# A change to a kernel

A Trainium2 kernel in raw Bass. Each change is traced through the code before it is run; then its result is given, and at the end why.

## The inputs

From the reference program:

~~~python
kernel_name = 'mk_hybrid_d4_jaxref_r8_c849c6'
~~~

The reference program's inputs, by name, type and shape:

~~~text
L0_attn_a_x: float32 [2, 1024, 128]
L0_attn_a_Wq: float32 [128, 128]
L0_attn_a_bq: float32 [128]
L0_attn_a_Wk: float32 [128, 128]
L0_attn_a_bk: float32 [128]
L0_attn_a_Wv: float32 [128, 128]
L0_attn_a_bv: float32 [128]
L0_attn_a_Wo: float32 [128, 128]
L0_attn_a_bo: float32 [128]
L0_attn_b_Wq: float32 [128, 128]
L0_attn_b_Wk: float32 [128, 32]
L0_attn_b_Wv: float32 [128, 32]
L0_attn_b_Wo: float32 [128, 128]
L0_ffn_w1: float32 [128, 512]
L0_ffn_b1: float32 [512]
L0_ffn_w2: float32 [512, 128]
L0_ffn_b2: float32 [128]
L1_attn_a_ln1_w: float32 [128]
L1_attn_a_ln1_b: float32 [128]
L1_attn_a_conv_w: float32 [128, 1, 4]
L1_attn_a_conv_b: float32 [128]
L1_attn_a_qk_w: float32 [128, 128]
L1_attn_a_v_w: float32 [128, 128]
L1_attn_a_g_w: float32 [128, 128]
L1_attn_a_g_b: float32 [128]
L1_attn_a_o_w: float32 [128, 128]
L1_attn_a_onorm_w: float32 [128]
L1_attn_a_onorm_b: float32 [128]
L1_attn_a_gamma_attn: float32 [16, 1, 1]
L1_attn_a_ln2_w: float32 [128]
L1_attn_a_ln2_b: float32 [128]
L1_attn_a_gate_w: float32 [512, 128]
L1_attn_a_up_w: float32 [512, 128]
L1_attn_a_down_w: float32 [128, 512]
L1_attn_a_gamma1: float32 [128]
L1_attn_a_gamma2: float32 [128]
L1_attn_b_Wq: float32 [128, 128]
L1_attn_b_bq: float32 [128]
L1_attn_b_Wk: float32 [128, 128]
L1_attn_b_bk: float32 [128]
L1_attn_b_Wv: float32 [128, 128]
L1_attn_b_bv: float32 [128]
L1_attn_b_Wo: float32 [128, 128]
L1_attn_b_bo: float32 [128]
L1_ffn_wqkv: float32 [2, 128, 1536]
L1_ffn_q_scale: float32 [2, 64]
L1_ffn_k_scale: float32 [2, 64]
L1_ffn_wo: float32 [2, 512, 128]
L1_ffn_ln_g: float32 [2, 128]
L1_ffn_ln_b: float32 [2, 128]
L1_ffn_w1: float32 [2, 128, 682]
L1_ffn_b1: float32 [2, 682]
L1_ffn_w2: float32 [2, 341, 128]
L1_ffn_b2: float32 [2, 128]
L2_attn_a_Wq: float32 [128, 128]
L2_attn_a_bq: float32 [128]
L2_attn_a_Wk: float32 [128, 128]
L2_attn_a_bk: float32 [128]
L2_attn_a_Wv: float32 [128, 128]
L2_attn_a_bv: float32 [128]
L2_attn_a_Wo: float32 [128, 128]
L2_attn_a_bo: float32 [128]
L2_attn_b_ln_g: float32 [128]
L2_attn_b_ln_b: float32 [128]
L2_attn_b_sq_w: float32 [128, 128]
L2_attn_b_sq_b: float32 [128]
L2_attn_b_srw_w: float32 [128, 128]
L2_attn_b_srw_b: float32 [128]
L2_attn_b_res_scale: float32 [1]
L2_attn_b_in_proj_w: float32 [128, 512]
L2_attn_b_conv_w: float32 [256, 4]
L2_attn_b_conv_b: float32 [256]
L2_attn_b_x_proj_w: float32 [256, 40]
L2_attn_b_dt_w: float32 [8, 256]
L2_attn_b_dt_b: float32 [256]
L2_attn_b_A_log: float32 [256, 16]
L2_attn_b_D: float32 [256]
L2_attn_b_out_proj_w: float32 [256, 128]
L2_ffn_W_fc: float32 [512, 128]
L2_ffn_ln_w: float32 [512]
L2_ffn_ln_b: float32 [512]
L2_ffn_W_proj: float32 [128, 512]
L3_attn_a_Wq: float32 [8, 128, 128]
L3_attn_a_bq: float32 [8, 128]
L3_attn_a_Wk: float32 [8, 128, 128]
L3_attn_a_bk: float32 [8, 128]
L3_attn_a_Wv: float32 [8, 128, 128]
L3_attn_a_bv: float32 [8, 128]
L3_attn_a_Wo: float32 [8, 128, 128]
L3_attn_a_bo: float32 [8, 128]
L3_attn_a_g1: float32 [8, 128]
L3_attn_a_be1: float32 [8, 128]
L3_attn_a_g2: float32 [8, 128]
L3_attn_a_be2: float32 [8, 128]
L3_attn_a_W1: float32 [8, 128, 512]
L3_attn_a_c1: float32 [8, 512]
L3_attn_a_W2: float32 [8, 512, 128]
L3_attn_a_c2: float32 [8, 128]
L3_attn_a_gf: float32 [128]
L3_attn_a_bef: float32 [128]
L3_attn_b_theta_log: float32 [64]
L3_attn_b_nu_log: float32 [64]
L3_attn_b_gamma_log: float32 [64]
L3_attn_b_B_re: float32 [64, 128]
L3_attn_b_B_im: float32 [64, 128]
L3_attn_b_C_re: float32 [128, 64]
L3_attn_b_C_im: float32 [128, 64]
L3_attn_b_D: float32 [128]
L3_ffn_ln1_scale: float32 [128]
L3_ffn_ln1_shift: float32 [128]
L3_ffn_wq: float32 [128, 128]
L3_ffn_wk: float32 [128, 128]
L3_ffn_wv: float32 [128, 128]
L3_ffn_wo: float32 [128, 128]
L3_ffn_bo: float32 [128]
L3_ffn_ln2_scale: float32 [128]
L3_ffn_ln2_shift: float32 [128]
L3_ffn_gate_w: float32 [128, 8]
L3_ffn_w1: float32 [8, 128, 256]
L3_ffn_w2: float32 [8, 128, 256]
L3_ffn_w3: float32 [8, 256, 128]
~~~

## The kernel

This version passes the check below. Parts that the changes do not touch are left out, as marked.

~~~python
import numpy as np
import concourse.bass as bass
from concourse import mybir
from contextlib import ExitStack
F32 = mybir.dt.float32
BF16 = mybir.dt.bfloat16
I32 = mybir.dt.int32
ACT = mybir.ActivationFunctionType
ALU = mybir.AluOpType
AX = mybir.AxisListType
PLAN = ["L0a", "L0f", "L0b", "L0f", "L1a", "L1f0", "L1f1", "L1b", "L1f0", "L1f1", "L2a", "L2f", "L2m", "L2f",
        "L3a0", "L3a1", "L3a2", "L3a3", "L3a4", "L3a5", "L3a6", "L3a7", "L3f", "L3l", "L3f"]
# ... lines 13 to 52 left out
    row = HEADS_KV % 8
# ... lines 54 to 119 left out
        two = lambda v: np.concatenate([v, v])[:, None]
# ... lines 121 to 177 left out
        two = lambda n: np.concatenate([i[p + n], i[p + n]])[:, None]
# ... lines 179 to 186 left out
    at, where = 0, {}
# ... lines 188 to 198 left out
        self.flags, self.name, self.line, self.at = flags, name, None, {}
    def up(self, key=None, by=1):
        self.line = self.flags.line_of(self.name)
        self.line[1] += by
        self.at[key] = self.newest()
        return (self.line[0], by)
    def also(self, key):
        self.at[key] = self.newest()
    def on(self, key):
        return (None, 0) if COUNTING[0] else self.at[key]
# ... lines 209 to 212 left out
class Flags:
    def __init__(self, nc, ctx):
        self.nc, self.ctx, self.all, self.lines, self.engine = nc, ctx, {}, {}, None
# ... lines 216 to 224 left out
    def restart(self):
        for line in self.lines.values():
# ... lines 227 to 235 left out
    def wait_ge(self, sem, value):
        if self.seen.get(id(sem), 0) < value:
            self.seen[id(sem)] = value
            self.e.wait_ge(sem, value)
# ... lines 240 to 307 left out
def program(nc, plan, wall, half, pad, xin, out):
    where, _ = places(plan)
    ctx = ExitStack()
    with ctx:
# ... lines 312 to 324 left out
        PS = ctx.enter_context(nc.psum_tensor("PS", [128, 4096], F32))
        F = Flags(nc, ctx)
# ... lines 327 to 332 left out
        def bank(k, n=512):
# ... lines 334 to 1203 left out
            for c in (0, 2):
                w.wait_ge(*F.ln_out.on(((s, 1), c)))
                e.tensor_copy(HP[:, c // 2, 3:515], h[:, cs(c)]).then_inc(*F.conv_in_dve.up((s, c)))
            for b in range(2):
                o = xc[:, 1024 * b:1024 * b + 1024]
                w.wait_ge(*F.conv_in_act.on((s, 2 * b + 1)))
                w.wait_ge(*F.conv_in_dve.on((s, 2 * b)))
                e.tensor_scalar(o, HP[:, b, 3:1027], W("cw")[:, 3:4], W("conv_b"), ALU.mult, ALU.add).then_inc(*F.dve_step.up())
                for j in range(3):
                    w.wait_ge(*F.dve_step.newest())
                    t = stt(e, o, HP[:, b, j:j + 1024], W("cw")[:, j:j + 1], o, ALU.mult, ALU.add)
                    t.then_inc(*(F.dve_step.up() if j < 2 else F.conv_out.up((s, b))))
            for c in ALL:
                w.wait_ge(*F.conv_norm.on((s, c)))
                e.tensor_scalar(SM[:, 64 * c:64 * c + 64], bank(c, 64), 1e-24, None, ALU.max).then_inc(*F.conv_norm_max.up((s, c)))
            rsqrt_dve(e, w, s, SM[:, 0:256], slot(0, 256), slot(1, 256))
            w.wait_ge(*F.rsqrt_root.on(s))
            for c in ALL:
                stacked(e, w, SM[:, 64 * c:64 * c + 64], slot(4 + c)).then_inc(*F.conv_parts.up((s, c)))
            for c in ALL:
                d = KPAD[:, c // 2, 1 + 512 * (c % 2):513 + 512 * (c % 2)]
                w.wait_ge(*F.conv_wide.on((s, c)))
                w.wait_ge(*F.conv_k.on((s, c)))
                e.tensor_tensor(d, d, bank(c), ALU.mult).then_inc(*F.conv_k_unit.up((s, c)))
            for b in range(2):
                t_ = slice(1024 * b, 1024 * b + 1024)
                if b == 0:
                    w.wait_ge(*F.conv_gate.on((s, 1)))
                    w.wait_ge(*F.conv_v_copied.on((s, 1)))
                    e.tensor_tensor(s1[:, t_], v[:, t_], g[:, t_], ALU.mult).then_inc(*F.dve_step.up())
                    w.wait_ge(*F.dve_step.newest())
                    e.tensor_tensor(s1[:, t_], s1[:, t_], dec, ALU.mult).then_inc(*F.conv_decayed.up((s, 0)))
                w.wait_ge(*F.conv_decayed1.on(s) if b else F.conv_decayed.on((s, 0)))
                w.wait_ge(*F.conv_k_unit.on((s, 2 * b + 1)))
                e.tensor_tensor(v[:, t_], KPAD[:, b, 0:1024], W("rot"), ALU.add).then_inc(*F.dve_step.up())
                w.wait_ge(*F.dve_step.newest())
                e.tensor_tensor(s1[:, t_], s1[:, t_], v[:, t_], ALU.mult).then_inc(*F.dve_step.up())
                w.wait_ge(*F.dve_step.newest())
                e.tensor_tensor_scan(v[:, t_], C("ONE")[:, 0:1].to_broadcast([128, 1024]), s1[:, t_], 0.0, ALU.mult, ALU.add).then_inc(*F.dve_step.up())
                w.wait_ge(*F.dve_step.newest())
                w.wait_ge(*F.conv_rdecay.on(s))
                e.tensor_tensor(v[:, t_], v[:, t_], rdec, ALU.mult).then_inc(*F.dve_step.up())
                w.wait_ge(*F.dve_step.newest())
                e.tensor_tensor(v[:, t_], v[:, t_], KPAD[:, b, 1:1025], ALU.mult).then_inc(*F.conv_mixed.up((s, b)))
            drain(ln_dve(e, w, (s, 2), ALL, LA))
            for c in ALL:
                w.wait_ge(*F.ln_out.on(((s, 2), c)))
                stt(e, x1[:, cs(c)], h[:, cs(c)], W("gamma1"), n[:, cs(c)], ALU.mult, ALU.add).then_inc(*F.conv_x1.up((s, c)))
            drain(ln_dve(e, w, (s, 3), ALL, LA))
            def add(e, w, c, p):
                stt(e, x1[:, cs(c)], p, W("gamma2"), x1[:, cs(c)], ALU.mult, ALU.add).then_inc(*F.conv_x2.up((s, c)))
            drain(glu_dve(e, w, s, None, 4, LATE, add))
        def l1a_pool(e, w, s, W):
            v, g, dec, s1, x1 = big(6), big(7), big(8)[:, 0:1024], big(9), big(10)
            w.wait_ge(*x_ready(s - 1, 3))
            e.memset(HP[:, :, 0:3], 0.0)
            e.memset(KPAD[:, :, 0:1], 0.0)
            e.memset(dec[:, 0:1], 1.0).then_inc(*F.conv_zero.up(s))
            for k in (1, 2, 3):
                if k == 2:
                    w.wait_ge(*F.conv_gate.on((s, 3)))
                    w.wait_ge(*F.conv_v_copied.on((s, 3)))
                    w.wait_ge(*F.conv_decay.on(s))
                    e.tensor_tensor(s1[:, 1024:2048], v[:, 1024:2048], g[:, 1024:2048], ALU.mult).then_inc(*F.pool_step.up())
                    w.wait_ge(*F.pool_step.newest())
                    e.tensor_tensor(s1[:, 1024:2048], s1[:, 1024:2048], dec, ALU.mult).then_inc(*F.conv_decayed1.up(s))
                drain(ln_pool(e, w, (s, k), ALL))
            for c in ALL:
                w.wait_ge(*F.conv_x2.on((s, c)))
                e.tensor_tensor(X[:, cs(c)], X[:, cs(c)], x1[:, cs(c)], ALU.add).then_inc(*x_done[c].up(s))
        QH = big(2, 2).rearrange("p (r z t) -> p r z t", r=4, z=2)
        KH = big(4, 2).rearrange("p (r z t) -> p r z t", r=4, z=2)
        VH = big(6, 2).rearrange("p (t n) -> p t n", t=8)
        KB = big(8)[:, 0:256].rearrange("p (r t) -> p r t", r=4)
        VB = big(8)[:, 256:768]
        PW = [big(9)[:, 256 * i:256 * i + 256].rearrange("p (g t) -> p g t", g=2) for i in range(4)]
        PTR = [big(9)[:, 1024 + 256 * i:1280 + 256 * i].rearrange("p (g t) -> p g t", g=2) for i in range(3)]
        PARTS = [AR[:, 22528 + 512 * i:23040 + 512 * i] for i in range(2)]
        OB = AR[:, 23552:25600].rearrange("p (r t) -> p r t", r=4)
        RN = SM[:, 128:256]
# ... lines 1284 to 1290 stand in the diff
            first, second = [], []
            if c < 4:
                keys, queries = {0: 0, 1: 1, 2: 2, 3: 3}, {5: 4, 6: 5, 8: 6, 9: 7}
                for j in [x[n] for x in (keys, queries) if n in x]:
                    first += [("a", c, j)]
                    second += [("b", c, j)]
                for j, at in enumerate((1, 2, 3, 4, 6, 7, 9, 10)):
                    if n == at:
                        second = [("norm", c, j)] + second
                if n == 10:
                    first += [("turn", c, 0)]
                wide = 11 if c else 12
                if n in (wide, wide + 1):
                    first += [("wide", c, 2 * (n - wide))]
                    second += [("wide", c, 2 * (n - wide) + 1)]
                second += [("v", c, j) for j, at in enumerate((7, 10, 14, 15) if c else (7, 10, 11, 11)) if n == at]
            if 2 <= c <= 4:
                if n == 4:
                    first += [("wo", c - 2, 0)]
                if n == 13:
                    second += [("ln", c - 2, 0)]
            if 3 <= c <= 5 and n == 0:
                first += [("back", c - 3, 0)]
            return first, second
        def l1f_banks():
            items = [x for u in SLOTS for part in l1f_dense(u) for x in part if x[0] not in ("norm", "ln", "back")]
            return deal((5, 6, 7), items)
        def unit(u):
            c, n = u // 16, u % 16
            return c, n // 4, n % 4
        def shift_act(e, w, k, src, ready, c):
            w.wait_ge(*ready(c))
            copy(e, big(1)[0:64, cs(c)], src[0:64, cs(c)]).then_inc(*F.half_copied.up((k, c)))
        def shift_dve(e, w, k, src, ready, c):
            h, first = big(1), 512 * c + (1 if c % 2 == 0 else 0)
            w.wait_ge(*ready(c))
            if c % 2 == 0:
                e.memset(h[64:128, 512 * c:512 * c + 1], 0.0)
            e.tensor_copy(h[64:128, first:512 * c + 512], src[64:128, first - 1:512 * c + 511]).then_inc(*F.half_shifted.up((k, c)))
        def l1f_x(s):
            return (lambda c: F.ln_out.on((s, c))) if plan[s] == "L1f0" else (lambda c: F.geglu_x.on((s - 1, c)))
        def score_at(u):
            return bank(u % 2, 256).rearrange("p (g t) -> p g t", g=2)
        TURNED = bank(2, 256).rearrange("p (g t) -> p g t", g=2)
        def l1f_pe(e, w, s, W):
            h, at = big(1), l1f_banks()
            shifted = lambda c: [F.half_copied.on(((s, 1), c)), F.half_shifted.on(((s, 1), c))]
            norm = {c: ln_pe(e, w, (s, 1), h, shifted, [c], {c: 4}, {c: 4}, {c: 12 + (c + 1) % 2}) for c in ALL}
            def wo(c, k):
                w.wait_ge(*F.win_o.on((s, c, 3)))
                w.wait_ge(*free[k])
                mm(e, bank(k), *[(W("wo")[:, ts_(r)], OB[:, r, :]) for r in range(4)]).then_inc(*F.win_wo.up((s, c)))
                free[k] = F.win_x1.on((s, c))
            def dense(items):
                for x in items:
                    name, c, j = x
                    if name in ("a", "b"):
                        r, z = ITEMS[j]
                        k, turn = at[x], name == "b"
                        if j == 0:
                            w.wait_ge(*F.half_copied.on(((s, 0), c)))
                            w.wait_ge(*F.half_shifted.on(((s, 0), c)))
                        w.wait_ge(*free[k])
                        t = mm(e, bank(k), (W(PROJ[z][1 if turn else 0])[:, ts_(r)], h[:, cs(c)]))
                        if turn:
                            t.then_inc(*F.head_mm_turned.up((s, c, j)))
                            free[k] = F.head_sin.on((s, c, j))
                        else:
                            t.then_inc(*F.head_mm.up((s, c, j)))
                            free[k] = F.head_cos.on((s, c, j))
                    if name == "norm":
                        g = 32 * ITEMS[j][1] + 2 * ITEMS[j][0]
                        w.wait_ge(*F.head_squared.on((s, c, j)))
                        if j % 4 == 0:
                            w.wait_ge(*free[4])
                        for i in range(4):
                            t = mm(e, bank(4)[:, 8 * i + g:8 * i + g + 2], (slot(j % 4)[:, ts_(i)], C("BLK64C")))
                        t.then_inc(*F.head_norm.up((s, c, j)))
                        free[4] = F.head_norm_max.on((s, c, ITEMS[j][1]))
                    if name == "v":
                        k = at[x]
                        w.wait_ge(*free[k])
                        mm(e, bank(k), (h[:, ts_(4 * c + j)], W("v"))).then_inc(*F.head_v.up((s, c, j)))
                        free[k] = F.head_v_copied.on((s, c, j))
                    if name == "turn":
                        k = at[x]
                        w.wait_ge(*F.head_parts.on((s, c)))
                        w.wait_ge(*free[k])
                        turned(e, bank(k), PARTS[c % 2], 8).then_inc(*F.head_turned.up((s, c)))
                        free[k] = F.head_rows.on((s, c))
                    if name == "wide":
                        k = at[x]
                        w.wait_ge(*F.head_rows.on((s, c)))
                        w.wait_ge(*free[k])
                        mm(e, bank(k), (H["EXP64"][:, ts_(j)], turned_rows(PARTS[c % 2], 8))).then_inc(*F.head_wide.up((s, c, j)))
                        free[k] = F.head_k.on((s, c, j))
                    if name == "wo":
                        wo(c, at[x])
                    if name == "ln":
                        next(norm[c])
                    if name == "back":
                        drain(norm[c])
            def scores(u, g):
                c, r, i = unit(u)
                z, sv, top, P = c % 2, score_at(u), c % 2 == 0 and i == 0, slice(64 * g, 64 * g + 64)
                q, k = QH[P, r, z, ts_(i)], KH[P, r, z, :]
                e.matmul(sv[:, g, :], H["I"], H["BAND0" if top else "BAND"], start=True, stop=False)
                e.matmul(sv[0:64, g, 0:64], q[:, 0:64], k[:, 128 * i:128 * i + 64], start=False, stop=top)
                if not top:
                    e.matmul(sv[0:64, g, 64:128], q[:, 0:64], k[:, 128 * i - 64:128 * i] if i else KB[P, r, :], start=False, stop=True)
                return e.matmul(sv[64:128, g, :], q[:, 64:128], k[:, ts_(i)], start=False, stop=True)
            def values(u, part):
                c, r, i = unit(u)
                tb, tile = PTR[u % 3], 4 * (c % 2) + i
                for g in range(2):
                    d, o = slice(128 * r + 64 * g, 128 * r + 64 * g + 64), bank(3)[64 * g:64 * g + 64, ts_(i)]
                    if part == "low":
                        t = e.matmul(o[:, 0:64], VH[0:64, tile, d], tb[0:64, g, 0:64], start=True, stop=(tile == 0))
                    if part == "odd":
                        t = e.matmul(o[:, 64:128], VH[:, tile, d], tb[:, g, 64:128], start=True, stop=True)
                    if part == "up":
                        t = e.matmul(o[:, 0:64], VH[64:128, tile - 1, d] if i else VB[64:128, d], tb[64:128, g, 0:64], start=False, stop=True)
                return t
            for u in SLOTS:
                first, second = l1f_dense(u)
                if 0 <= u < 64:
                    c, r, i = unit(u)
                    if i == 0 and r == 0:
                        w.wait_ge(*F.head_k.on((s, c, 3)))
                        w.wait_ge(*F.head_sum.on((s, c, 7)))
                        w.wait_ge(*F.head_v_copied.on((s, c, 3)))
                        if c % 2:
# ... lines 1423 to 1444 stand in the diff
                if 0 <= u - 2 < 64:
                    pw, pv = PW[(u - 2) % 4], TURNED
                    w.wait_ge(*F.win_p.on((s, u - 2)))
                    w.wait_ge(*(F.win_pt.on((s, u - 3)) if u >= 3 else free[2]))
                    for g in range(2):
                        t = e.transpose(pv[:, g, :], pw[:, g, :], C("I"))
                    t.then_inc(*F.win_turned.up((s, u - 2)))
                dense(second)
            free[0], free[1], free[2] = F.win_exp.on((s, 62)), F.win_exp.on((s, 63)), F.win_pt.on((s, 63))
            wo(3, 5)
            glu = glu_pe(e, w, s, h, normal((s, 1)), W("w1")[:, 384:768], W("w1")[:, 0:384], W("w2"), 3, GLU7, lambda c: F.geglu_x.on((s, c)))
            next(glu)
            next(norm[3])
            next(glu)
            drain(norm[3])
            drain(glu)
        def l1f_act(e, w, s, W):
            h, x1, at = big(1), big(10), l1f_banks()
            norm = {c: ln_act(e, w, (s, 1), h, [c], {c: 4}, {c: 4}, W("lg"), W("lb"), {c: 12 + (c + 1) % 2}) for c in ALL}
            added = lambda c: F.win_x1.on((s, c))
            for c in ALL:
                shift_act(e, w, (s, 0), big(0), l1f_x(s), c)
            for u in SLOTS:
                first, second = l1f_dense(u)
                if 0 <= u < 64:
                    c, r, i = unit(u)
                    nm, pw, sv = NM[u % 8], PW[u % 4], score_at(u)
                    rq = RN[:, 64 * (c % 2) + 8 * i + 2 * r:64 * (c % 2) + 8 * i + 2 * r + 2]
                    w.wait_ge(*F.win_bias.on((s, u)))
                    if u >= 4:
                        w.wait_ge(*F.win_turned.on((s, u - 4)))
# ... lines 1476 to 1484 stand in the diff
                for x in first + second:
                    name, c, j = x
                    if name == "a":
                        if 8 * c + j >= 4:
                            w.wait_ge(*F.head_norm.on((s, c, j - 4) if j >= 4 else (s, c - 1, j + 4)))
                        w.wait_ge(*F.head_mm.on((s, c, j)))
                        e.activation(slot(j % 4), bank(at[x]), ACT.Square).then_inc(*F.head_squared.up((s, c, j)))
                    if name == "v":
                        w.wait_ge(*F.head_v.on((s, c, j)))
                        if c >= 2 and j == 3:
                            w.wait_ge(*F.head_tail.on((s, c - 1 if c % 2 == 0 else c - 2)))
                        copy(e, VH[:, 4 * (c % 2) + j, :], bank(at[x])).then_inc(*F.head_v_copied.up((s, c, j)))
                    if name == "turn":
                        w.wait_ge(*F.head_turned.on((s, c)))
                        copy(e, turned_rows(PARTS[c % 2], 8), bank(at[x])[0:24, :]).then_inc(*F.head_rows.up((s, c)))
                    if name == "back":
                        drain(norm[c])
                c, n = u // 16 + 1, u % 16
                if 2 <= c <= 4 and n == 5:
                    shift_act(e, w, (s, 1), x1, added, c - 2)
                if 2 <= c <= 4 and n == 15:
                    next(norm[c - 2])
                    next(norm[c - 2])
            shift_act(e, w, (s, 1), x1, added, 3)
            glu = glu_act(e, w, s, ACT.Gelu, W("b1")[:, 3:6], 3, GLU7)
            next(norm[3])
            next(glu)
            next(norm[3])
            next(glu)
            drain(norm[3])
            drain(glu)
        def l1f_dve(e, w, s, W):
            x, h, x1, at = big(0), big(1), big(10), l1f_banks()
            norm = {c: ln_dve(e, w, (s, 1), [c], {c: 4}) for c in ALL}
            added = lambda c: F.win_x1.on((s, c))
            roots = {}
            for c in ALL:
                shift_dve(e, w, (s, 0), x, l1f_x(s), c)
            def x1_add(c, k):
                w.wait_ge(*F.win_wo.on((s, c)))
                e.tensor_tensor(x1[:, cs(c)], bank(k), x[:, cs(c)], ALU.add).then_inc(*F.win_x1.up((s, c)))
                shift_dve(e, w, (s, 1), x1, added, c)
            for u in SLOTS:
                if 0 <= u < 64:
                    c, r, i = unit(u)
                    nm, rq = NM[u % 8], RN[:, 64 * (c % 2) + 8 * i + 2 * r:64 * (c % 2) + 8 * i + 2 * r + 2]
                    w.wait_ge(*F.win_score.on((s, u)))
                    w.wait_ge(*F.head_root.on((s, c, 0)))
                    e.tensor_reduce(nm[:, 0:2], score_at(u), AX.X, ALU.max, negate=True).then_inc(*F.dve_step.up())
                    w.wait_ge(*F.dve_step.newest())
                    e.tensor_tensor(nm[:, 2:4], nm[:, 0:2], rq, ALU.mult).then_inc(*F.win_bias.up((s, u)))
                if 0 <= u - 1 < 64:
                    nm = NM[(u - 1) % 8]
                    w.wait_ge(*F.win_exp.on((s, u - 1)))
                    e.reciprocal(nm[:, 4:6], nm[:, 4:6]).then_inc(*F.win_recip.up((s, u - 1)))
                first, second = l1f_dense(u - 1) if u > -16 else ([], [])
                for x_ in first + second:
                    name, c, j = x_
                    if name in ("a", "b"):
                        r, z = ITEMS[j]
                        _, _, s1, s2, tc, tsn, dst = PROJ[z]
                        pos = cs(c % 2)
                        if name == "a":
                            w.wait_ge(*F.head_squared.on((s, c, j)))
                            stt(e, dst[:, r, c % 2, :], bank(at[x_]), W(s1), W(tc)[:, pos], ALU.mult, ALU.mult).then_inc(*F.head_cos.up((s, c, j)))
                        else:
                            if 8 * c + j >= 4:
                                w.wait_ge(*F.head_sum.on((s, c, j - 4) if j >= 4 else (s, c - 1, j + 4)))
                            w.wait_ge(*F.head_mm_turned.on((s, c, j)))
                            stt(e, slot(4 + j % 4), bank(at[x_]), W(s2), W(tsn)[:, pos], ALU.mult, ALU.mult).then_inc(*F.head_sin.up((s, c, j)))
                    if name == "norm" and j in (3, 7):
                        z = ITEMS[j][1]
                        rn = RN[:, 64 * (c % 2) + 32 * z:64 * (c % 2) + 32 * z + 32]
                        w.wait_ge(*F.head_norm.on((s, c, j)))
                        e.tensor_scalar(rn, bank(4)[:, 32 * z:32 * z + 32], 1e-24, None, ALU.max).then_inc(*F.head_norm_max.up((s, c, z)))
                        w.wait_ge(*F.head_norm_max.on((s, c, z)))
                        roots[c, z] = root_steps(e, w, rn, SV[:, 64:96], SV[:, 96:128], (s, c, z))
                        next(roots[c, z])
                    if name == "wide":
                        d = KH[:, j, c % 2, :]
# ... lines 1565 to 1571 left out
                if 0 <= u - 2 < 64:
                    if u >= 5:
                        w.wait_ge(*F.win_pv.on((s, u - 5)))
                    w.wait_ge(*F.win_turned.on((s, u - 2)))
                    e.tensor_copy(PTR[(u - 2) % 3], TURNED).then_inc(*F.win_pt.up((s, u - 2)))
# ... lines 1577 to 1591 left out
        def l1f_pool(e, w, s, W):
            for u in SLOTS:
# ... lines 1594 to 1606 left out
                if u in (1, 33):
# ... lines 1608 to 1610 left out
                    if c == 2:
                        w.wait_ge(*F.win_pv.on((s, 28)))
# ... lines 1613 to 2511 left out
~~~

## The check

Each version is built for the chip and then run in the instruction-level simulator with its race detector on. The run must end, and the outputs must be finite and agree with the reference within bounds. A version can fail by a data race, a semaphore race, a deadlock, NaN or inf, wrong values, a read of memory that it has not written, or a refusal by the build. The simulator fills memory that was never written with NaN and refuses most reads of bytes that still belong to an earlier tile. The race detector takes semaphore waits and drains, with what follows from them, as order. Queue order serves between TensorE's matmuls and transposes, except in the row-tile case below; on another engine it does not order a compute instruction's write after an earlier compute instruction's read, whatever the distance. It also counts as data races, when nothing orders them, two engines on one PSUM bank and 32-partition quadrant, reads included; two matmuls from different row tiles of one tiling mode into one bank and quadrant; and two Pool instructions in which different Q7 cores both read or both write the same 16 partitions, the cores being counted from each operand's start partition. A wait on an engine's compute instruction covers its earlier compute instructions. Most reads of SBUF or PSUM bytes last written under another tensor's name are refused, padding included.

## Change 1, to the kernel above

~~~diff
--- before.py
+++ after.py
@@ -1284,7 +1284,7 @@
         NM = [SM[:, 8 + 8 * i:14 + 8 * i] for i in range(8)]
         PROJ = [("q", "qs", "sq", "sqs", "tqc", "tqs", QH), ("k", "ks", "sk", "sks", "tkc", "tks", KH)]
         ITEMS = [(r, z) for z in (1, 0) for r in range(4)]
-        SLOTS = range(-16, 67)
+        SLOTS = range(-16, 68)
         GLU7 = [6, 7, 5, 0, 1, 2, 3]
         def l1f_dense(slot_):
             c, n = slot_ // 16 + 1, slot_ % 16
@@ -1423,22 +1423,24 @@
                             w.wait_ge(*F.head_tail.on((s, c)))
                     w.wait_ge(*(free[u] if u < 2 else F.win_exp.on((s, u - 2))))
                     scores(u, 0).then_inc(*F.win_score_one.up((s, u)))
-                if 0 <= u - 3 < 64:
-                    c, r, i = unit(u - 3)
-                    w.wait_ge(*F.win_pt.on((s, u - 3)))
+                if 0 <= u - 4 < 64:
+                    c, r, i = unit(u - 4)
+                    w.wait_ge(*F.win_pt.on((s, u - 4)))
                     if i == 0:
                         w.wait_ge(*free[3])
-                    values(u - 3, "odd")
-                    t = values(u - 3, "low")
-                    t.then_inc(*(F.win_low if i or c % 2 else F.win_pv).up((s, u - 3)))
+                    values(u - 4, "odd")
+                    if u > 4:
+                        w.wait_ge(*F.win_pv.on((s, u - 5)))
+                    t = values(u - 4, "low")
+                    t.then_inc(*(F.win_low if i or c % 2 else F.win_pv).up((s, u - 4)))
                 if 0 <= u < 64:
                     w.wait_ge(*F.win_score_one.on((s, u)))
                     scores(u, 1).then_inc(*F.win_score.up((s, u)))
-                if 0 <= u - 3 < 64:
-                    c, r, i = unit(u - 3)
+                if 0 <= u - 4 < 64:
+                    c, r, i = unit(u - 4)
                     if i or c % 2:
-                        w.wait_ge(*F.win_low.on((s, u - 3)))
-                        values(u - 3, "up").then_inc(*F.win_pv.up((s, u - 3)))
+                        w.wait_ge(*F.win_low.on((s, u - 4)))
+                        values(u - 4, "up").then_inc(*F.win_pv.up((s, u - 4)))
                     if i == 3:
                         free[3] = F.win_o.on((s, c, r))
                 dense(first)
@@ -1476,9 +1478,9 @@
                     for g in range(2):
                         t = e.activation(pw[:, g, :], sv[:, g, :], ACT.Exp, bias=nm[:, 2 + g:3 + g], scale=rq[:, g:g + 1], accum_out=nm[:, 4 + g:5 + g])
                     t.then_inc(*F.win_exp.up((s, u)))
-                if 0 <= u - 3 < 64 and u % 4 == 2:
-                    c, r, i = unit(u - 3)
-                    w.wait_ge(*F.win_pv.on((s, u - 3)))
+                if 0 <= u - 4 < 64 and u % 4 == 3:
+                    c, r, i = unit(u - 4)
+                    w.wait_ge(*F.win_pv.on((s, u - 4)))
                     if r == 0 and c:
                         w.wait_ge(*F.win_wo.on((s, c - 1)))
                     copy(e, OB[:, r, :], bank(3)).then_inc(*F.win_o.up((s, c, r)))
~~~

### Trace

1. The diff, hunk by hunk.
 - `SLOTS` becomes `range(-16, 68)`. The PE, ACT, DVE and Pool loops each gain slot 67.
 - In `l1f_pe`, `values` goes from unit u-3 to unit u-4. This touches PTR, VH, VB, bank 3, `win_pt`, `win_low`, `win_pv` and `free[3]`. A wait on `win_pv` (u-5) is added between "odd" and "low".
 - The "up" part likewise moves to u-4.
 - In `l1f_act`, the copy of bank 3 into OB moves to u-4, under `u % 4 == 3`.

2. Loop ends. The last `values` needs u-4 = 63, so u = 67, which is the new last slot. On ACT the first copy is at u = 7 (unit 3, i = 3, 7 % 4 = 3) and the last at u = 67 (unit 63). All sixteen rows are copied. `l1f_dense(67)` has c = 5, n = 3; the c < 4, 2 <= c <= 4 and n == 0 branches all miss, so it is empty. DVE calls `l1f_dense(66)`, c = 5, n = 2, also empty. The banks dealt by `l1f_banks` are unchanged. The trip closes for the printed parts; DVE lines 1577-1591 and most Pool lines are left out.

3. Is three PTR buffers enough with one more slot of delay? DVE writes `PTR[(u - 2) % 3]` after `w.wait_ge(*F.win_pv.on((s, u - 5)))`. For unit k that is `win_pv` of k-3, the previous user of the same buffer. At u = 5 unit 3 writes PTR[0] after `win_pv` of unit 0, whose increment is on "low", issued after "odd". At u = 65 unit 63 waits on 60. The overwrite is safe, because "odd", "low" and "up" of the old unit all precede or carry that increment.

4. Can that wait now close a cycle? `win_pv` of u-5 is issued in PE slot u-1. To reach it, PE needs `win_pt` of u-5 (DVE slot u-3) and `win_exp` of u-3 (ACT slot u-3). PE's own transpose in slot u waits on `win_pt` of u-3, made in DVE slot u-1, which needs `win_pv` of u-6 from PE slot u-2. With u = 20: DVE copies unit 18 after PE slot 19 did unit 15; PE slot 20 transposes unit 18 after DVE slot 19 copied unit 17, itself after `win_pv` of 14 in PE slot 18. Every arrow goes back at least one slot, or forward within PE's own earlier code. No cycle.

5. Row tiles in bank 3. "low" uses VH partitions 0:64, "up" partitions 64:128, and both write bank 3 on the same quadrants. The Trainium skill's PSUM page says that two TensorE writes from different row tiles of one tiling mode into one bank and quadrant collide. Within a unit, `win_low` is waited on before "up". Across units, the old code waited on `win_pt` of u-3, which follows the transpose of u-3, issued after "up" of u-4. Now `win_pt` of u-4 follows a transpose issued in slot u-2, while "up" of u-5 is issued in slot u-1, so that cover is gone. The added `if u > 4: w.wait_ge(*F.win_pv.on((s, u - 5)))` stands before "low" and restores it. At u = 4 no earlier unit exists. At u = 5, unit 0 (c = 0, i = 0) increments `win_pv` from "low", so the key exists. Closed for "low".

6. "odd" is issued before that wait. Is it exposed to "up" of u-5? "odd" reads `VH[:, tile, d]` and `tb[:, g, 64:128]`, all 128 rows, so it is not a 64-row tile of the mode that "up" uses; the collision rule names different row tiles of one mode. A full-height tile beside a half-height one also occurs when "low" follows "odd" with no wait between, though there both start at partition 0. Columns differ too: for i = 1, "odd" writes 192:256 while the previous "up" at i = 0 wrote 0:64. For i = 0, `free[3]` is waited on first, and its copy waited for the previous `win_pv`. TensorE matmuls complete in program order, so the bit-clear by start=True in "odd" comes after the earlier accumulation. "low" then sets bits on its own columns and "up" adds there, with no start on bank 3 between. The remaining risk is only how the detector classes a full-height tile beside a half-height one.

7. Bank 3 hand-over. At unit 15, PE slot 19 sets `free[3] = win_o (0, 3)`. ACT slot 19 waits on `win_pv` of 15, then copies. PE slot 20 waits on that before "odd" of unit 16. ACT slot 19 needs `win_bias` of 19, hence `win_score` of 19, which is in PE slot 19 ahead of "up" of 15. Nothing in it needs PE slot 20. No cycle.

8. OB and `wo`. `wo` of chunk 0 is in `first` at c = 2, n = 4, so u = 20, and waits on `win_o` (0, 3), made in ACT slot 19: one slot of margin remains. The next write of OB[:, 0] is unit 19, ACT slot 23, behind `win_wo` of chunk 0. ACT slot 21 (`n == 5`) waits on `win_x1` of chunk 0, which follows that `wo`; the DVE line that calls `x1_add` is left out, but its input arrives in PE slot 20 as before. The last `wo(3, 5)` comes after the loop and waits on `win_o` (3, 3) from ACT slot 67.

9. VH overwritten too soon? Chunk 2 writes tile 0 from `head_v` issued in slot 16 + 7 = 23. The last `values` of chunk 0 is slot 19, earlier on PE, so the wait on `head_v` covers it. Chunk 3 begins at slot 39; chunk 1 ends at slot 35. Closed.

10. VB and KB. They are read at i = 0 of odd chunks, lastly unit 28. The Pool at u = 33 waits on `win_pv` of 28, now from PE slot 32 instead of 31. The read is protected by key, not by slot. PE slot 32, as far as "up" of 28, needs the transpose of 29 and so `win_p` of 29. PE must get `win_p` of 29 in its slot 31, so Pool work placed after slot 33 cannot supply it in a working order of the loop; the exact Pool lines are left out.

11. The new `win_pv` wait is on a count that PE alone raises; its `win_pv` increments come in unit order 0 to 63, by "low" or "up". No second incrementing engine appears. The last trip waits on unit 62. The internals of `Flags` are left out, and the call follows its normal form.

12. Weighing. Buffer reuse, loop ends, the OB phase and the accumulation bits all hold on the printed lines. The riskiest new access is "low" of u-4 into bank 3 straight after "up" of u-5; the added `win_pv` wait orders it. What stays open is the detector's view of "odd" after "up" and the unseen Pool lines. The forecast is a pass.

Verdict before the run: it passes the check (chance of passing: 84 in 100).

### Result

The version passed the check. It also gave the right result on a Trainium2 chip.

## Why change 1 passed

A near version failed with a data race:

~~~text
PsumBankConflict: PSUM bank conflict (core 0): PE WRITE(PS) and the earlier PE WRITE(PS) both use PSUM bank 3, partitions 0-31, and nothing orders them: the earlier instruction is PE instruction #2456 and engine PE is only synchronized with PE instructions through #2451. PSUM collision: two Tensor Engine matmuls from different row tiles (stationary operands at SBUF partitions 64 and 0, tiling mode 64x64) write the same PSUM bank quadrant (partitions 0-63 and 0-63) without ordering. The PE array runs different row tiles of one tiling mode concurrently; on trn2 this is NRT error 1004 (PSUM_COLLISION) at 4 or more fp32 columns per matmul and silently wrong sums at 1-2 columns.
[cut]
~~~

From that version to this one:

~~~diff
--- before.py
+++ after.py
@@ -1430,4 +1430,6 @@
                         w.wait_ge(*free[3])
                     values(u - 4, "odd")
+                    if u > 4:
+                        w.wait_ge(*F.win_pv.on((s, u - 5)))
                     t = values(u - 4, "low")
                     t.then_inc(*(F.win_low if i or c % 2 else F.win_pv).up((s, u - 4)))
~~~

The easiest place to break is bank 3 between units. `values(..., "up")` has its stationary operand at partitions 64:128 of VH, or of VB where i is 0, and "low" at VH partitions 0:64, so they are different row tiles writing the same bank and quadrants.

Before the change, `w.wait_ge(*F.win_pt.on((s, u - 3)))` covered this. That copy follows the transpose issued in slot u-1, after "up" of u-4. Now the wait names u-4, whose transpose was issued in slot u-2, while "up" of u-5 is issued in slot u-1. The old cover is gone.

`w.wait_ge(*F.win_pv.on((s, u - 5)))` before "low" orders the pair directly. The near version lacks just this wait. Its message names operands at partitions 64 and 0, mode 64x64, bank 3, with PE synchronized only through #2451 while the earlier write is #2456. "up" of one unit and "low" of the next fit that, likely the pair meant.

The deciding rule, in the message and in the Trainium skill's PSUM page, is that different row tiles of one tiling mode must not write one bank and quadrant unordered. PTR reuse keeps its own wait, `F.win_pv.on((s, u - 5))` on DVE.

The trace in hindsight. The forecast was right. Step 5 decided it: it found the lost `win_pt` cover and the wait that replaces it.

Step 4 is false in "Every arrow goes back at least one slot, or forward within PE's own earlier code": DVE slot u waits on `win_turned` of u-2, issued in PE slot u, a cross-engine arrow inside one slot. Its conclusion of no cycle holds. Step 10 is false in "lastly unit 28": chunk 3 is odd too, so the last such read is unit 60; 28 is the last in chunk 1.

Step 6 is inexact in "with no wait between": from u = 5 on, the new `win_pv` wait stands between "odd" and "low", but it names unit u-5 and so does not order that "odd". Step 6 left open how "odd" after "up" is classed; the pass settles that for the checker, and the chip result was right. Steps 2, 8, 10 and 11 touched left-out lines; the pass shows no fault there.

To carry over. When a pipeline stage is delayed by a unit, recheck which earlier TensorE instruction each retained wait now covers, above all between matmuls from different row tiles into one PSUM bank and quadrant.
